# Haar-domain convolution block with norms, depthwise mixing, inverse transform and blur

A Trainium2 kernel in raw Bass, and a series of changes to it. Each change is traced through the code, then its result is given.

Four phases run over 8 images, with DRAM scratch tensors z_d, u_d and y_d between them. phase_conv1 loads x through an 11-slot ring, takes channel statistics on the vector engine, averages them over groups by matmul, folds the scale into w_f, and lets the tensor engine fill three PSUM tensors that the scalar engine evacuates to zt and squares in place. phase_mix applies Gelu, a depthwise 3x3 split between the tensor and vector engines, a per-image norm, two pointwise products and a residual. phase_conv2 expands to four sub-bands, applies Gelu, inverts the transform and adds x; phase_blur normalises, blurs by banded matmuls with a hi/lo split, and adds the residual. Each engine runs its own program, and semaphore thresholds computed from the loop indices order them; several semaphores begin with an increment that stands for buffers free at the start.

## The inputs

The reference program's inputs, by name, type and shape:

~~~text
x: float32 [8, 128, 256, 256]
L0_conv_w_c1: float32 [128, 512]
L0_conv_b_c1: float32 [128]
L0_conv_bn1_g: float32 [128]
L0_conv_bn1_b: float32 [128]
L0_conv_dw_w: float32 [128, 1, 3, 3]
L0_conv_dw_b: float32 [128]
L0_conv_gn_g: float32 [128]
L0_conv_gn_b: float32 [128]
L0_conv_pw1_w: float32 [128, 128]
L0_conv_pw1_b: float32 [128]
L0_conv_pw2_w: float32 [128, 128]
L0_conv_pw2_b: float32 [128]
L0_conv_w_c2: float32 [512, 128]
L0_conv_b_c2: float32 [512]
L0_conv_bn2_g: float32 [512]
L0_conv_bn2_b: float32 [512]
L1_conv_kernel: float32 [4, 4]
~~~

## The kernel

This version passes the check below. Parts that the changes do not touch are left out, as marked.

~~~python
import numpy as np
import concourse.bass as bass
from concourse import mybir
from contextlib import ExitStack
F32 = mybir.dt.float32
F32R = mybir.dt.float32r
BF16 = mybir.dt.bfloat16
ALU = mybir.AluOpType
ACT = mybir.ActivationFunctionType
AX = mybir.AxisListType
B, C, H, W = 8, 128, 256, 256
HW = H * W
H2, W2 = H // 2, W // 2
HW2 = H2 * W2
GRP = 4
NG = C // GRP
EPS = 1e-5
BANK = 512
TAPS = 9
BN_W = 6
V_BC1, V_BN1G, V_BN1B, V_DWB, V_GNG, V_GNB, V_PW1B, V_PW2B = range(8)
V_BC2, V_BN2G, V_BN2B, V_DWW = 8, 12, 16, 20
V_ALL = V_DWW + TAPS
K_ID = 0
K_G4 = K_ID + C
K_GM = K_G4 + C
K_TM = K_GM + NG
K_HM = K_TM + 4 * 128
K_H1 = K_HM + 2 * 4 * 128
K_ALL = K_H1 + W
HALO_ROWS = 3
Q_STEP = 32
HALO_P = 2 * Q_STEP + 4 * HALO_ROWS
# ... lines 34 to 54 left out
    def __init__(self, engine, semaphore, base=0):
        self.engine, self.semaphore, self.base, self.n = engine, semaphore, base, 0
    def link(self, instruction):
        self.n += 1
        instruction.then_inc(self.semaphore, 1)
        self.engine.wait_ge(self.semaphore, self.base + self.n)
def build(nc, x, vec, wc1, pw1, pw2, wc2, kern, halo_k, const, out):
    z_d = nc.dram_tensor("z_scratch", (C, B, HW2), F32, kind="Internal").ap()
    u_d = nc.dram_tensor("u_scratch", (C, B, HW2), F32, kind="Internal").ap()
    y_d = nc.dram_tensor("y_scratch", (B, C, H, W), F32, kind="Internal").ap()
    with ExitStack() as keep:
        def sbk(name, shape, dt=F32):
            return keep.enter_context(nc.sbuf_tensor(name, shape, dt))
        K = sbk("constants", [128, K_ALL])
        V = sbk("vectors", [128, V_ALL])
        KR = sbk("blur_taps", [128, 16])
        HK = sbk("blur_halo_taps", [128, 4])
# ... lines 72 to 85 left out
        sem = lambda name: keep.enter_context(nc.semaphore(name))
# ... lines 87 to 95 left out
NS = 11
AGAIN = 6
LOADS = CH1 + AGAIN
LINKS1 = 5
def conv_position(load):
    return load - AGAIN
def phase_conv1(nc, kp, x, vec, wc1, kern, halo_k, const, z_d):
    K, V, n128 = kp["K"], kp["V"], kp["n128"]
    CW = ROWS1 * W
    ZW = CW // 4
    with ExitStack() as ctx:
        sb = lambda name, shape, dt=F32: ctx.enter_context(nc.sbuf_tensor(name, shape, dt))
        ps = lambda name, shape: ctx.enter_context(nc.psum_tensor(name, shape, F32))
        sem = kp["sem"]
        ring = sb("x_ring", [128, NS, CW])
        stats = sb("x_stats", [128, CH1 * CW // BANK, BN_W])
        w_ph = sb("w_phase", [128, 4, C])
        w_f = sb("w_folded", [128, 4, C])
        zt = sb("z_tile", [128, 2, ZW])
        w_sub = zt[:, 0, 0:4 * C].rearrange("p (s o) -> p s o", o=C)
        t_ab = zt[:, 1, 0:4 * C].rearrange("p (s o) -> p s o", o=C)
        mv = sb("x_mean_var", [128, 2])
        waiter = sb("waiter1", [128, 1])
        d = sb("x_dev", [128, 1])
        ve = sb("x_var_eps", [128, 1])
        rs = sb("x_rstd", [128, 1])
        negb = sb("group_mean_now", [128, 1])
        bias = sb("z_bias", [128, 1])
        zp = [ps(f"z_psum{i}", [128, ZW]) for i in range(3)]
# ... lines 125 to 144 left out
        def chunk_of(load):
            return load if load < CH1 else load - CH1
        @block.sync
        def _(sp):
            n = 0
            for dst, src in ((K[:], const), (V[:], vec), (w_sub, wc1), (kp["KR"][:], kern),
                             (kp["HK"][:], halo_k)):
                sp.dma_start(dst, src).then_inc(s_const, 16)
            with sp.Fori(0, B) as b:
                for load in range(LOADS):
                    before = load - NS
                    if 0 <= before < AGAIN:
                        sp.wait_ge(s_stat, b * CH1 + before + 1)
                    elif before >= 0:
                        sp.wait_ge(s_conv, b * CH1 + CH1 + conv_position(before) + 1)
                    else:
                        sp.wait_ge(s_conv, b * CH1 + conv_position(load + NS) + 1)
                    c0 = chunk_of(load) * CW
                    sp.dma_start(ring[:, load % NS, :],
                                 xv[bass.ds(b, 1), :, c0:c0 + CW].rearrange("b c n -> c (b n)")
                                 ).then_inc(s_x[load % NS], 16)
        @block.gpsimd
        def _(pool):
            pool.memset(kp["neg_half"][:], -0.5).then_inc(s_set, 1)
            pool.memset(n128[:], 1.0 / C).then_inc(s_set, 1)
            pool.memset(kp["quarter"][:], 1.0 / GRP).then_inc(s_set, 1)
            pool.wait_ge(s_set, 3)
            with pool.Fori(0, B) as b:
                pool.wait_ge(s_ve, b + 1)
                nc.gpsimd.tensor_tensor(rs[:], ve[:], kp["neg_half"][:, 0:1], ALU.pow).then_inc(s_rs, 1)
        @block.vector
        def _(dve):
            dve.wait_ge(s_const, 16 * 5)
            pair = w_sub.rearrange("p (a b) o -> p a b o", b=2)
            nc.vector.tensor_tensor(t_ab[:, 0:2, :], pair[:, :, 0, :], pair[:, :, 1, :], ALU.add).then_inc(s_prep, 1)
            nc.vector.tensor_tensor(t_ab[:, 2:4, :], pair[:, :, 0, :], pair[:, :, 1, :], ALU.subtract).then_inc(s_prep, 1)
            dve.wait_ge(s_prep, 2)
            tp = t_ab.rearrange("p (a b) o -> p a b o", b=2)
            wp = w_ph[:].rearrange("p (a b) o -> p a b o", b=2)
            nc.vector.tensor_tensor(wp[:, :, 0, :], tp[:, :, 0, :], tp[:, :, 1, :], ALU.add).then_inc(s_prep, 1)
            nc.vector.tensor_tensor(wp[:, :, 1, :], tp[:, :, 0, :], tp[:, :, 1, :], ALU.subtract).then_inc(s_prep, 1)
            dve.wait_ge(s_prep, 4)
            nc.vector.tensor_scalar(w_ph[:], w_ph[:], 0.5, None, ALU.mult).then_inc(s_prep, 1)
            dve.wait_ge(s_prep, 5)
            with dve.Fori(0, B) as b:
                for c in range(CH1):
                    dve.wait_ge(s_x[c % NS], b * 32 + 16 * (c // NS + 1))
                    for k in range(CW // BANK):
                        ins = nc.vector.bn_stats(stats[:, c * (CW // BANK) + k, :],
                                                 ring[:, c % NS, k * BANK:(k + 1) * BANK])
                    ins.then_inc(s_stat, 1)
                dve.wait_ge(s_stat, b * CH1 + CH1)
                nc.vector.memset(waiter[:], 0.0)
                nc.vector.bn_aggr(mv[:], stats[:].rearrange("p a b -> p (a b)")).then_inc(s_mv, 1)
                dve.wait_ge(s_mv, b * 2 + 1)
                ch = Chain(dve, s_link, b * LINKS1)
                dve.wait_ge(s_avg, b * 2 + 1)
                ch.link(nc.vector.tensor_copy(kp["x_gmean"][:, bass.ds(b, 1)], small[:, 0:1]))
                ch.link(nc.vector.tensor_copy(kp["x_cmean"][:, bass.ds(b, 1)], mv[:, 0:1]))
                ch.link(nc.vector.tensor_tensor(d[:], mv[:, 0:1], small[:, 0:1], ALU.subtract))
                ch.link(nc.vector.scalar_tensor_tensor(d[:], d[:], d[:], mv[:, 1:2], ALU.mult, ALU.add))
                ch.link(nc.vector.tensor_copy(negb[:], small[:, 0:1]))
                nc.vector.tensor_copy(mv[:, 1:2], d[:]).then_inc(s_mv, 1)
                dve.wait_ge(s_avg, b * 2 + 2)
                nc.vector.tensor_scalar(ve[:], small[:, 1:2], EPS, None, ALU.add).then_inc(s_ve, 1)
                dve.wait_ge(s_rs, b + 1)
                nc.vector.tensor_scalar(w_f[:], w_ph[:], rs[:], None, ALU.mult).then_inc(s_fold, 1)
                dve.wait_ge(s_bmm, b + 1)
                dve.wait_ge(s_sq, b * CH1 + 3)
                nc.vector.tensor_scalar(bias[:], small[:, 2:3], -1.0, None, ALU.mult).then_inc(s_bias, 1)
                assert ch.n == LINKS1
        @block.tensor
        def _(pe):
            pe.sem_inc(s_conv, CH1)
            pe.wait_ge(s_const, 16 * 5)
            pe.wait_ge(s_set, 3)
            with pe.Fori(0, B) as b:
                pe.wait_ge(s_mv, b * 2 + 1)
                nc.tensor.matmul(small[:, 0:1], K[:, K_G4:K_G4 + C], mv[:, 0:1], start=True, stop=True).then_inc(s_avg, 1)
                pe.wait_ge(s_mv, b * 2 + 2)
                nc.tensor.matmul(small[:, 1:2], K[:, K_G4:K_G4 + C], mv[:, 1:2], start=True, stop=True).then_inc(s_avg, 1)
                pe.wait_ge(s_fold, b + 1)
                for p in range(4):
                    ins = nc.tensor.matmul(small[:, 2:3], w_f[:, p, :], negb[:], start=(p == 0), stop=(p == 3))
                ins.then_inc(s_bmm, 1)
                for q in range(CH1):
                    load = q + AGAIN
                    pe.wait_ge(s_x[load % NS], b * 32 + 16 * (load // NS + 1))
                    pe.wait_ge(s_sq, b * CH1 + max(q, 2) + 1)
                    px = ring[:, load % NS, :].rearrange("c (i a j e) -> c a e i j", a=2, e=2, j=W2)
                    for half in range(2):
                        rows = slice(half * 4, half * 4 + 4)
                        for p in range(4):
                            ins = nc.tensor.matmul(zp[q % 3][:, half * BANK:(half + 1) * BANK],
                                                   w_f[:, p, :], px[:, p // 2, p % 2, rows, :],
                                                   start=(p == 0), stop=(p == 3))
                    ins.then_inc(s_conv, 1)
        @block.scalar
        def _(act):
            zv = z_d.rearrange("c b n -> b c n")
            act.sem_inc(s_sq, 3)
            for i in range(2):
                act.sem_inc(s_zst[i], 16)
            with act.Fori(0, B) as b:
                act.wait_ge(s_bias, b + 1)
                for q in range(CH1):
                    act.wait_ge(s_conv, b * CH1 + CH1 + q + 1)
                    act.wait_ge(s_zst[q % 2], b * 16 * (CH1 // 2) + 16 * (q // 2 + 1))
                    nc.scalar.activation(zt[:, q % 2, :], zp[q % 3][:], ACT.Identity, bias=bias[:],
                                         accum_out=kp["z_sum"][:, bass.ds(b * CH1 + q, 1)]).then_inc(s_evac, 1)
                    act.wait_ge(s_evac, b * CH1 + q + 1)
                    nc.scalar.activation(zp[q % 3][:], zp[q % 3][:], ACT.Square, bias=bias[:],
                                         accum_out=kp["z_sq"][:, bass.ds(b * CH1 + q, 1)]).then_inc(s_sq, 1)
                    chunk = chunk_of(q + AGAIN)
                    act.dma_start(zv[bass.ds(b, 1), :, chunk * ZW:(chunk + 1) * ZW].rearrange("b c n -> c (b n)"),
                                  zt[:, q % 2, :]).then_inc(s_zst[q % 2], 16)
            for i in range(2):
                act.wait_ge(s_zst[i], 16 + 16 * B * CH1 // 2)
R2 = BANK // W2
STEPS = H2 // R2
PE_TAPS = 5
LINKS_LN = 6
def phase_mix(nc, kp, pw1, pw2, z_d, u_d):
    K, V, n128, neg_half = kp["K"], kp["V"], kp["n128"], kp["neg_half"]
    gram = kp["gram"]
    DVE_TAPS = TAPS - PE_TAPS
    with ExitStack() as ctx:
        sb = lambda name, shape, dt=F32: ctx.enter_context(nc.sbuf_tensor(name, shape, dt))
        ps = lambda name, shape: ctx.enter_context(nc.psum_tensor(name, shape, F32))
# ... lines 274 to 285 left out
        mv = sb("o_mean_var", [128, 2])
        waiter = sb("waiter2", [128, 1])
        t = sb("small_columns", [128, 8])
        bn1_a = sb("bn1_scale", [128, 1])
# ... lines 290 to 325 left out
        def tap(k, j):
            kh, kw = k // 3, k % 3
            return plane[:, j * R2 + kh:j * R2 + kh + R2, kw:kw + W2]
        def rows_of(j):
            return plane[:, 1 + j * R2:1 + (j + 1) * R2, 1:1 + W2]
        @block.sync
        def _(sp):
            sp.dma_start(w1[:], pw1).then_inc(s_w, 16)
            sp.dma_start(w2[:], pw2).then_inc(s_w, 16)
            with sp.Fori(0, B) as b:
                for j in range(STEPS):
                    sp.wait_ge(s_h, b * (STEPS + 1) + j + 1)
                    sp.dma_start(z_in[:, j % 4, :],
                                 zv[bass.ds(b, 1), :, j * BANK:(j + 1) * BANK].rearrange("b c n -> c (b n)")
                                 ).then_inc(s_z[j % 4], 16)
                for j in range(STEPS):
                    sp.wait_ge(s_u, b * STEPS + j + 1)
                    sp.dma_start(uv[bass.ds(b, 1), :, j * BANK:(j + 1) * BANK].rearrange("b c n -> c (b n)"),
                                 u_t[:, j % 4, :]).then_inc(s_ust[j % 4], 16)
            for i in range(4):
                sp.wait_ge(s_ust[i], 16 + 16 * B * STEPS // 4)
        @block.gpsimd
        def _(pool):
            pool.memset(plane[:].rearrange("p a b -> p (a b)"), 0.0).then_inc(s_zero, 1)
            pool.memset(u_tr[:, :, :, C:C + 1], 1.0).then_inc(s_zero, 1)
            pool.wait_ge(s_pow, 1)
            nc.gpsimd.tensor_tensor(t[:, 3:4], t[:, 2:3], neg_half[:, 0:1], ALU.pow).then_inc(s_rs, 1)
            with pool.Fori(0, B) as b:
                pool.wait_ge(s_pow, b + 2)
                nc.gpsimd.tensor_tensor(t[:, 3:4], t[:, 2:3], neg_half[:, 0:1], ALU.pow).then_inc(s_rs, 1)
        @block.vector
        def _(dve):
            N = float(B * HW2)
# ... lines 359 to 367 left out
            lk.link(nc.vector.tensor_tensor(t[:, 6:7], V[:, V_BC1:V_BC1 + 1], t[:, 5:6], ALU.subtract))
            dve.wait_ge(s_rs, 1)
            lk.link(nc.vector.tensor_tensor(bn1_a[:], t[:, 3:4], V[:, V_BN1G:V_BN1G + 1], ALU.mult))
            nc.vector.scalar_tensor_tensor(bn1_d[:], t[:, 6:7], bn1_a[:], V[:, V_BN1B:V_BN1B + 1],
                                           ALU.mult, ALU.add).then_inc(s_bn1, 1)
            for k in range(PE_TAPS):
                nc.vector.tensor_scalar(diag[:, k, :], K[:, K_ID:K_ID + C], V[:, V_DWW + k:V_DWW + k + 1],
                                        None, ALU.mult).then_inc(s_bn1, 1)
            dve.wait_ge(s_w, 32)
            for i in range(4):
                dve.sem_inc(s_ust[i], 16)
            with dve.Fori(0, B) as b:
                taps = Chain(dve, s_lk_tap, b * STEPS * DVE_TAPS)
                for j in range(STEPS):
                    dve.wait_ge(s_dw, b * STEPS + j + 1)
                    for n, k in enumerate(range(PE_TAPS, TAPS)):
                        ins = nc.vector.scalar_tensor_tensor(
# ... lines 385 to 391 left out
                dve.wait_ge(s_o, (b + 1) * STEPS)
                nc.vector.memset(waiter[:], 0.0)
                ln.link(nc.vector.bn_aggr(mv[:], bst[:].rearrange("p a b -> p (a b)")))
                nc.vector.tensor_tensor(t[:, 0:1], mv[:, 0:1], V[:, V_DWB:V_DWB + 1], ALU.add).then_inc(s_lnm, 1)
# ... lines 396 to 401 left out
                dve.wait_ge(s_lna, b * 2 + 2)
                nc.vector.tensor_scalar(t[:, 2:3], small[:, 1:2], EPS, None, ALU.add).then_inc(s_pow, 1)
                dve.wait_ge(s_rs, b + 2)
                ln.link(nc.vector.tensor_tensor(t[:, 6:7], t[:, 3:4], V[:, V_GNG:V_GNG + 1], ALU.mult))
                ln.link(nc.vector.tensor_scalar(w1f[:], w1[:], t[:, 6:7], None, ALU.mult))
                nc.vector.scalar_tensor_tensor(t[:, 7:8], t[:, 5:6], t[:, 6:7], V[:, V_GNB:V_GNB + 1],
                                               ALU.mult, ALU.add).then_inc(s_ln, 1)
                dve.wait_ge(s_lnb, b + 1)
                nc.vector.tensor_tensor(b1[:], small[:, 2:3], V[:, V_PW1B:V_PW1B + 1], ALU.add).then_inc(s_b1, 1)
                for j in range(STEPS):
                    dve.wait_ge(s_p2, b * STEPS + j + 1)
                    dve.wait_ge(s_ust[j % 4], b * 16 * (STEPS // 4) + 16 * (j // 4 + 1))
                    if j >= 4:
                        dve.wait_ge(s_tr, b * STEPS + j - 3)
                    nc.vector.scalar_tensor_tensor(
                        u_t[:, j % 4, :].rearrange("p (r c) -> p r c", c=W2),
                        p2_p[:].rearrange("p (r c) -> p r c", c=W2), V[:, V_PW2B:V_PW2B + 1],
                        rows_of(j), ALU.add, ALU.add).then_inc(s_u, 1)
                dve.wait_ge(s_gm, (b + 1) * STEPS)
                ln.link(nc.vector.tensor_tensor(gram[:], gram[:], g_p[:, 0:C + 1], ALU.add))
                assert ln.n == LINKS_LN
        @block.tensor
        def _(pe):
            pe.wait_ge(s_bn1, 1 + PE_TAPS)
            pe.wait_ge(s_w, 32)
            pe.wait_ge(s_zero, 2)
            with pe.Fori(0, B) as b:
                for j in range(STEPS):
                    pe.wait_ge(s_h, 4 + b * (STEPS + 1) + j + 2)
                    if j >= 2:
                        pe.wait_ge(s_lk_tap, b * STEPS * DVE_TAPS + (j - 2) * DVE_TAPS + 1)
                    for k in range(PE_TAPS):
                        ins = nc.tensor.matmul(dw_p[j % 2][:], diag[:, k, :], tap(k, j),
                                               start=(k == 0), stop=(k == PE_TAPS - 1))
                    ins.then_inc(s_dw, 1)
                pe.wait_ge(s_lnm, b * 2 + 1)
                nc.tensor.matmul(small[:, 0:1], n128[:], t[:, 0:1], start=True, stop=True).then_inc(s_lna, 1)
                pe.wait_ge(s_lnm, b * 2 + 2)
                nc.tensor.matmul(small[:, 1:2], n128[:], t[:, 1:2], start=True, stop=True).then_inc(s_lna, 1)
                pe.wait_ge(s_ln, b + 1)
                nc.tensor.matmul(small[:, 2:3], w1[:], t[:, 7:8], start=True, stop=True).then_inc(s_lnb, 1)
                def pw1_step(j):
                    if j >= 2:
                        pe.wait_ge(s_g1, b * STEPS + j - 1)
                    nc.tensor.matmul(p1_p[j % 2][:], w1f[:], o_buf[:, j, :], start=True, stop=True).then_inc(s_p1, 1)
                def pw2_step(j):
                    pe.wait_ge(s_g1, b * STEPS + j + 1)
                    if j >= 1:
                        pe.wait_ge(s_u, b * STEPS + j)
                    nc.tensor.matmul(p2_p[:], w2[:], v_t[:, j % 2, :], start=True, stop=True).then_inc(s_p2, 1)
                def transpose_step(j):
                    pe.wait_ge(s_u, b * STEPS + j + 1)
                    if j >= 2:
                        pe.wait_ge(s_ut, b * STEPS + j - 1)
                    for q in range(4):
                        ins = nc.tensor.transpose(tr_p[j % 2][:, q * C:(q + 1) * C],
                                                  u_t[:, j % 4, q * C:(q + 1) * C], K[:, K_ID:K_ID + C])
                    ins.then_inc(s_tr, 1)
# ... lines 460 to 475 left out
        @block.scalar
        def _(act):
            act.sem_inc(s_h, 4)
            act.wait_ge(s_bn1, 1)
            act.wait_ge(s_zero, 2)
            with act.Fori(0, B) as b:
                for j in range(STEPS):
                    act.wait_ge(s_z[j % 4], b * 16 * (STEPS // 4) + 16 * (j // 4 + 1))
                    nc.scalar.activation(rows_of(j), z_in[:, j % 4, :].rearrange("p (r c) -> p r c", c=W2),
                                         ACT.Gelu, scale=bn1_a[:], bias=bn1_d[:]).then_inc(s_h, 1)
                act.wait_ge(s_h, 4 + b * (STEPS + 1) + STEPS)
                act.sem_inc(s_h, 1)
                act.wait_ge(s_b1, b + 1)
                def evacuate(j):
                    act.wait_ge(s_tr, b * STEPS + j + 1)
                    if j >= 2:
                        act.wait_ge(s_gm, b * STEPS + j - 1)
                    nc.scalar.activation(u_tr[:, j % 2, :, 0:C], tr_p[j % 2][:].rearrange("p (q c) -> p q c", c=C),
                                         ACT.Copy).then_inc(s_ut, 1)
                for j in range(STEPS):
                    act.wait_ge(s_p1, b * STEPS + j + 1)
                    if j >= 2:
                        act.wait_ge(s_p2, b * STEPS + j - 1)
                    nc.scalar.activation(v_t[:, j % 2, :], p1_p[j % 2][:], ACT.Gelu, bias=b1[:]).then_inc(s_g1, 1)
                    if j >= 1:
                        evacuate(j - 1)
                evacuate(STEPS - 1)
ROWS3 = 16
UNITS3 = H // ROWS3
UW = ROWS3 * W // 4
def phase_conv2(nc, kp, wc2, x, u_d, y_d):
    K, V, neg_half, gram = kp["K"], kp["V"], kp["neg_half"], kp["gram"]
    bn2_a, bn2_d = kp["bn2_a"], kp["bn2_d"]
    with ExitStack() as ctx:
        sb = lambda name, shape, dt=F32: ctx.enter_context(nc.sbuf_tensor(name, shape, dt))
        ps = lambda name, shape: ctx.enter_context(nc.psum_tensor(name, shape, F32))
# ... lines 512 to 543 left out
        yv = y_d.rearrange("b c h w -> b c (h w)")
        XW = ROWS3 * W
        block = ctx.enter_context(nc.Block())
        @block.sync
        def _(sp):
            sp.dma_start(w[:], wc2).then_inc(s_w, 16)
            for i in range(4):
                sp.sem_inc(s_yst[i], 16)
            with sp.Fori(0, B) as b:
                for k in range(UNITS3):
                    i = k % 4
                    sp.wait_ge(s_mm, b * 2 * UNITS3 + 2 * k + 2)
                    sp.dma_start(u_t[:, i, :], uv[bass.ds(b, 1), :, k * UW:(k + 1) * UW].rearrange("b c n -> c (b n)")
                                 ).then_inc(s_u[i], 16)
                    sp.wait_ge(s_yst[i], b * 16 * (UNITS3 // 4) + 16 * (k // 4 + 1))
                    sp.dma_start(x_t[:, i, :], xv[bass.ds(b, 1), :, k * XW:(k + 1) * XW].rearrange("b c n -> c (b n)")
                                 ).then_inc(s_x[i], 16)
        @block.gpsimd
        def _(pool):
            pool.wait_ge(s_v, 5)
            nc.gpsimd.tensor_tensor(t4[:, 2, :], t4[:, 1, :], neg_half[:, 0:4], ALU.pow).then_inc(s_rs, 1)
            pool.sem_inc(s_bf, 2)
            with pool.Fori(0, B) as b:
                for k in range(UNITS3):
                    pool.wait_ge(s_ge, b * 2 * UNITS3 + 2 * k + 4)
                    pool.wait_ge(s_y, b * UNITS3 + k + 1)
                    gp = g_t[:, k % 2].rearrange("p (a b) n -> p a b n", b=2)
                    nc.gpsimd.tensor_tensor(s_t[:, k % 2, 0:2, :], gp[:, :, 0, :], gp[:, :, 1, :], ALU.add)
                    nc.gpsimd.tensor_tensor(s_t[:, k % 2, 2:4, :], gp[:, :, 0, :], gp[:, :, 1, :],
                                            ALU.subtract).then_inc(s_bf, 1)
        @block.vector
        def _(dve):
            N = float(B * HW2)
            lk = Chain(dve, s_lk)
            dve.sem_inc(s_y, 2)
            lk.link(nc.vector.memset(ones[:], 1.0))
            lk.link(nc.vector.tensor_scalar(neg_gm[:], kp["x_gmean"][:], -1.0, None, ALU.mult))
            nc.vector.tensor_scalar(mean_u[:], gram[:, C:C + 1], 1.0 / N, None, ALU.mult).then_inc(s_v, 1)
            dve.wait_ge(s_p, 1)
            nc.vector.tensor_copy(mean_row[:], cp[0][0:1, 0, 0:C]).then_inc(s_v, 1)
            dve.wait_ge(s_p, 2)
            nc.vector.scalar_tensor_tensor(cov[:], gram[:, 0:C], 1.0 / N, cp[0][:, 1, 0:C],
                                           ALU.mult, ALU.subtract).then_inc(s_v, 1)
            dve.wait_ge(s_p, 3)
            nc.vector.tensor_tensor(prod[:], w[:], cp[0][:, 2, :], ALU.mult).then_inc(s_v, 1)
            dve.wait_ge(s_p, 4)
            b2 = V[:, V_BC2:V_BC2 + 4]
            lk.link(nc.vector.tensor_tensor(t4[:, 0, :], cp[0][:, 3, 0:4], b2, ALU.add))
            nc.vector.tensor_scalar(t4[:, 1, :], cp[0][:, 3, 4:8], EPS, None, ALU.add).then_inc(s_v, 1)
            lk.link(nc.vector.tensor_tensor(t4[:, 3, :], b2, t4[:, 0, :], ALU.subtract))
            dve.wait_ge(s_rs, 1)
            lk.link(nc.vector.tensor_tensor(bn2_a[:], t4[:, 2, :], V[:, V_BN2G:V_BN2G + 4], ALU.mult))
            lk.link(nc.vector.tensor_tensor(t4[:, 4, :], t4[:, 3, :], bn2_a[:], ALU.mult))
            nc.vector.tensor_tensor(bn2_d[:], t4[:, 4, :], V[:, V_BN2B:V_BN2B + 4], ALU.add).then_inc(s_bn2, 1)
            with dve.Fori(0, B) as b:
                for k in range(UNITS3):
                    i = k % 4
                    dve.wait_ge(s_bf, b * UNITS3 + k + 3)
                    dve.wait_ge(s_x[i], b * 16 * (UNITS3 // 4) + 16 * (k // 4 + 1))
                    xp = x_t[:, i, :].rearrange("c (i a j e) -> c a e i j", a=2, e=2, j=W2)
                    sums = s_t[:, k % 2].rearrange("c s (i j) -> c s i j", j=W2)
                    for a in range(2):
                        for e in range(2):
                            ins = nc.vector.scalar_tensor_tensor(xp[:, a, e], sums[:, 2 * a], 0.5, xp[:, a, e],
                                                                 ALU.mult, ALU.add)
                    ins.then_inc(s_half, 1)
                    dve.wait_ge(s_half, b * UNITS3 + k + 1)
                    for a in range(2):
                        for e in range(2):
                            ins = nc.vector.scalar_tensor_tensor(xp[:, a, e], sums[:, 2 * a + 1], (0.5, -0.5)[e],
                                                                 xp[:, a, e], ALU.mult, ALU.add)
                    ins.then_inc(s_y, 1)
        @block.tensor
        def _(pe):
            pe.sem_inc(s_mm, 8)
            pe.wait_ge(s_w, 16)
            pe.wait_ge(s_v, 1)
            nc.tensor.matmul(cp[0][0:1, 0, 0:C], mean_u[:], K[:, K_ID:K_ID + C], start=True, stop=True).then_inc(s_p, 1)
            pe.wait_ge(s_v, 2)
            nc.tensor.matmul(cp[0][:, 1, 0:C], mean_row[:], mean_row[:], start=True, stop=True).then_inc(s_p, 1)
            pe.wait_ge(s_v, 3)
            nc.tensor.matmul(cp[0][:, 2, :], cov[:], w[:], start=True, stop=True).then_inc(s_p, 1)
            pe.wait_ge(s_v, 4)
            for s in range(4):
                nc.tensor.matmul(cp[0][:, 3, s:s + 1], w[:, s * C:(s + 1) * C], mean_u[:], start=True, stop=True)
                ins = nc.tensor.matmul(cp[0][:, 3, 4 + s:5 + s], prod[:, s * C:(s + 1) * C], ones[:], start=True, stop=True)
            ins.then_inc(s_p, 1)
            pe.wait_ge(s_bn2, 1)
            with pe.Fori(0, B) as b:
                for k in range(UNITS3):
                    i = k % 4
                    pe.wait_ge(s_u[i], b * 16 * (UNITS3 // 4) + 16 * (k // 4 + 1))
                    for h in range(2):
                        pe.wait_ge(s_ge, b * 2 * UNITS3 + 2 * k + h + 1)
                        for s in range(4):
                            ins = nc.tensor.matmul(cp[h][:, s, :], w[:, s * C:(s + 1) * C],
                                                   u_t[:, i, h * BANK:(h + 1) * BANK], start=True, stop=True)
                        ins.then_inc(s_mm, 1)
        @block.scalar
        def _(act):
            act.sem_inc(s_ge, 2)
            act.wait_ge(s_bn2, 1)
            with act.Fori(0, B) as b:
                def finish(k):
                    i = k % 4
                    act.wait_ge(s_y, b * UNITS3 + k + 3)
                    nc.scalar.activation(junk[:], x_t[:, i, :], ACT.Square, bias=neg_gm[:, bass.ds(b, 1)],
                                         accum_out=kp["y_sq"][:, bass.ds(b, 1), k]).then_inc(s_sq, 1)
                    act.wait_ge(s_sq, b * UNITS3 + k + 1)
                    act.dma_start(yv[bass.ds(b, 1), :, k * XW:(k + 1) * XW].rearrange("b c n -> c (b n)"),
                                  x_t[:, i, :]).then_inc(s_yst[i], 16)
                for k in range(UNITS3):
                    act.wait_ge(s_bf, b * UNITS3 + k + 1)
                    for h in range(2):
                        act.wait_ge(s_mm, b * 2 * UNITS3 + 2 * k + h + 9)
                        for s in range(4):
                            more = {"accum_out": kp["ll_sum"][:, bass.ds(b, 1), 2 * k + h]} if s == 0 else {}
                            ins = nc.scalar.activation(g_t[:, k % 2, s, h * BANK:(h + 1) * BANK], cp[h][:, s, :],
                                                       ACT.Gelu, scale=bn2_a[:, s:s + 1], bias=bn2_d[:, s:s + 1], **more)
                        ins.then_inc(s_ge, 1)
                    if k >= 1:
                        finish(k - 1)
                finish(UNITS3 - 1)
            for i in range(4):
                act.wait_ge(s_yst[i], 16 + 16 * B * UNITS3 // 4)
PADW = W + 4
BODY4 = 8
UNITS4 = B * NG
HCH = 16
def phase_blur(nc, kp, y_d, out):
    K, neg_half = kp["K"], kp["neg_half"]
    nm_b, rs_b = kp["nm_b"], kp["rs_b"]
    LAST = UNITS4 // BODY4 - 1
    with ExitStack() as ctx:
        sb = lambda name, shape, dt=F32: ctx.enter_context(nc.sbuf_tensor(name, shape, dt))
        ps = lambda name, shape: ctx.enter_context(nc.psum_tensor(name, shape, F32))
# ... lines 680 to 715 left out
        def load(sp, n, slot):
            for t in range(2):
                sp.dma_start(y_t[:, slot, t], yv[bass.ds(n * GRP, GRP), t * 128:(t + 1) * 128, :].rearrange(
                    "c p w -> p c w")).then_inc(s_in[slot], 16)
# ... lines 720 to 728 left out
        def _(sp):
            for n in range(4):
                load(sp, n, n)
            sp.wait_ge(s_set, 4)
            load_halo(sp, 0, 0)
            load_halo(sp, 1, 1)
            def body(it, last):
                for i in range(BODY4):
                    n = it * BODY4 + i
                    sp.wait_ge(s_o, n * 2 + 2)
                    for t in range(2):
                        sp.dma_start(ov[bass.ds(n * GRP, GRP), t * 128:(t + 1) * 128, :].rearrange("c p w -> p c w"),
                                     o_t[:, i % 2, t]).then_inc(s_st[i % 2], 16)
                    if not (last and i >= 4):
                        load(sp, n + 4, i % 4)
                    if i % 4 == 1 and not last:
                        sp.wait_ge(s_hlo, it * 2 + i // 4 + 1)
                        load_halo(sp, it * 2 + i // 4 + 2, i // 4)
            with sp.Fori(0, LAST) as it:
                body(it, False)
            body(LAST, True)
            for i in range(2):
                sp.wait_ge(s_st[i], 32 + 32 * UNITS4 // 2)
        @block.gpsimd
        def _(pool):
            pool.memset(y_hi[:].bitcast(F32), 0.0).then_inc(s_set, 1)
            pool.memset(y_lo[:].bitcast(F32), 0.0).then_inc(s_set, 1)
            pool.memset(halo[:], 0.0).then_inc(s_set, 1)
            pool.memset(one_img[:], 0.0).then_inc(s_set, 1)
            pool.wait_ge(s_set, 4)
            pool.memset(one_img[:, 2:2 + W], 1.0).then_inc(s_set, 1)
            pool.wait_ge(s_v, 3)
            nc.gpsimd.tensor_tensor(st[:, 6, :], st[:, 5, :], neg_half[:, 0:B], ALU.pow).then_inc(s_rs, 1)
            def halo_rest(q, slot):
                pool.wait_ge(s_hhi, q + 1)
                part = slice(Q_STEP, Q_STEP + 4 * HALO_ROWS)
                nc.gpsimd.tensor_tensor(halo_r[part, slot], halo[part, slot], halo_r[part, slot].bitcast(F32),
                                        ALU.subtract).then_inc(s_hlo, 1)
                pool.wait_ge(s_hlo, q + 1)
            pool.wait_ge(s_rs, 1)
            halo_rest(0, 0)
            def body(it, last):
                for i in range(BODY4):
                    pool.wait_ge(s_hi, it * BODY4 + i + 1)
                    nc.gpsimd.tensor_tensor(
                        y_lo[:, i % 2, :, 2:2 + W], y_t[:, i % 4].rearrange("p t c w -> p (t c) w"),
                        y_hi[:, i % 2, :, 2:2 + W].bitcast(F32), ALU.subtract).then_inc(s_lo, 1)
                    if i % 4 == 2 and not (last and i > 4):
                        pool.wait_ge(s_lo, it * BODY4 + i + 1)
                        halo_rest(it * 2 + i // 4 + 1, (i // 4 + 1) % 2)
            with pool.Fori(0, LAST) as it:
                body(it, False)
            body(LAST, True)
        @block.scalar
        def _(act):
            def split_halo(loaded, slot):
                act.wait_ge(s_hin[slot], loaded)
                nc.scalar.activation(halo_r[:, slot], halo[:, slot], ACT.Copy).then_inc(s_hhi, 1)
            act.wait_ge(s_set, 3)
            split_halo(12 * 16, 0)
            def body(it, last):
                for i in range(BODY4):
                    n = it * BODY4 + i
                    act.wait_ge(s_in[i % 4], it * 64 + 32 * (i // 4 + 1))
                    act.wait_ge(s_mm, n * 2 + 6)
                    nc.scalar.activation(y_hi[:, i % 2, :, 2:2 + W], y_t[:, i % 4].rearrange("p t c w -> p (t c) w"),
                                         ACT.Copy).then_inc(s_hi, 1)
                    if i % 4 == 2 and not (last and i > 4):
                        nxt = i // 4 + 1
                        split_halo((it + nxt // 2 + 1) * (12 * 16), nxt % 2)
            with act.Fori(0, LAST) as it:
                body(it, False)
            body(LAST, True)
        @block.vector
        def _(dve):
            lk = Chain(dve, s_lk)
            NCH = float(HW)
# ... lines 806 to 817 left out
            lk.link(nc.vector.tensor_scalar(st[:, 7, :], st[:, 7, :], -1.0, None, ALU.mult))
            dve.wait_ge(s_rs, 1)
            for b in range(B):
                for j, col in enumerate((7, 6)):
                    ins = nc.vector.tensor_scalar(spread[:, j, b, :], K[:, K_GM:K_GM + NG], st[:, col, b:b + 1],
                                                  None, ALU.mult)
            ins.then_inc(s_v, 1)
            dve.wait_ge(s_p, 2)
            lk.link(nc.vector.tensor_copy(nm_b[:].rearrange("p b g -> p (b g)"), small[:, 512:512 + B * NG]))
            lk.link(nc.vector.tensor_copy(rs_b[:].rearrange("p b g -> p (b g)"), small[:, 512 + B * NG:512 + 2 * B * NG]))
            for kw in range(4):
                for kh in range(4):
                    mask = K[:, K_TM + kh * 128:K_TM + (kh + 1) * 128]
                    scalar = kp["KR"][:, kh * 4 + kw:kh * 4 + kw + 1]
                    if kh == 0:
                        lk.link(nc.vector.tensor_scalar(band[:, kw, :], mask, scalar, None, ALU.mult))
# ... lines 834 to 850 left out
                                    ALU.subtract).then_inc(s_v, 1)
            dve.wait_ge(s_p, 3)
            for t in range(2):
                ins = nc.vector.tensor_copy(field[:, t, :], yp[1 + t][:, 0, :])
            ins.then_inc(s_ready, 1)
            dve.wait_ge(s_ready, 1)
            for i in range(2):
                dve.sem_inc(s_st[i], 32)
            def body(it, last):
                for i in range(BODY4):
                    n = it * BODY4 + i
                    col = n
                    for t in range(2):
                        dve.wait_ge(s_mm, n * 2 + t + 9)
                        if t == 0:
                            dve.wait_ge(s_st[i % 2], it * (32 * BODY4 // 2) + 32 * (i // 2 + 1))
                        res = o_t[:, i % 2, t]
                        nc.vector.scalar_tensor_tensor(
                            res, field[:, t:t + 1, :].to_broadcast([128, GRP, W]),
                            nm_b[:].rearrange("p b g -> p (b g)")[:, bass.ds(col, 1)],
                            yp[2 * (i % 2) + t][:], ALU.mult, ALU.add).then_inc(s_ev, 1)
                        dve.wait_ge(s_ev, n * 2 + t + 5)
                        nc.vector.scalar_tensor_tensor(
                            res, res, rs_b[:].rearrange("p b g -> p (b g)")[:, bass.ds(col, 1)],
                            y_t[:, i % 4, t], ALU.mult, ALU.add).then_inc(s_o, 1)
# ... lines 876 to 879 left out
        def _(pe):
            pe.sem_inc(s_mm, 8)
            small = yp[0][:].rearrange("p c w -> p (c w)")
            pe.wait_ge(s_v, 2)
            nc.tensor.matmul(small[:, 0:2 * B], K[:, K_G4:K_G4 + C], st[:, 2:4, :].rearrange("p a b -> p (a b)"),
                             start=True, stop=True).then_inc(s_p, 1)
            pe.wait_ge(s_v, 4)
            nc.tensor.matmul(small[:, 512:512 + 2 * B * NG], kp["quarter"][:], spread[:].rearrange("p j b g -> p (j b g)"),
                             start=True, stop=True).then_inc(s_p, 1)
            pe.wait_ge(s_v, 5)
            pe.wait_ge(s_set, 5)
            for t in range(2):
                for kw in range(4):
                    nc.tensor.matmul(yp[1 + t][:, 0, :], band[:, kw, :], one_img[:, kw:kw + W],
                                     start=(kw == 0), stop=False)
                ins = nc.tensor.matmul(yp[1 + t][:, 0, :], cross[0:4 * HALO_ROWS, t, :],
                                       K[0:4 * HALO_ROWS, K_H1:K_H1 + W], start=False, stop=True)
            ins.then_inc(s_p, 1)
            pe.sem_inc(s_ev, 4)
            pe.wait_ge(s_ready, 1)
            def body(it, last):
                for i in range(BODY4):
                    n = it * BODY4 + i
                    pe.wait_ge(s_lo, n + 1)
                    if i % 4 == 0:
                        pe.wait_ge(s_hlo, it * 2 + i // 4 + 1)
                    for t in range(2):
                        pe.wait_ge(s_ev, n * 2 + t + 1)
                        dst = [yp[2 * (i % 2) + t][:, 2 * c:2 * c + 2, :] for c in range(2)]
                        src = lambda y, c, kw: y[:, i % 2, t * GRP + 2 * c:t * GRP + 2 * c + 2, kw:kw + W]
                        for kw in range(4):
                            for wt, y in ((band_hi, y_hi), (band_hi, y_lo), (band_lo, y_hi)):
                                for c in range(2):
                                    nc.tensor.matmul(dst[c], wt[:, kw, :], src(y, c, kw),
                                                     start=(kw == 0 and wt is band_hi and y is y_hi), stop=False)
                        for c in range(2):
                            ch = (i % 4) * GRP + 2 * c
                            ins = nc.tensor.matmul(dst[c], cross_r[0:HALO_P, t, :],
                                                   halo_r[:, i // 4, ch:ch + 2, :], start=False, stop=True)
                        ins.then_inc(s_mm, 1)
            with pe.Fori(0, LAST) as it:
                body(it, False)
            body(LAST, True)
def kernel(x, L0_conv_w_c1, L0_conv_b_c1, L0_conv_bn1_g, L0_conv_bn1_b, L0_conv_dw_w, L0_conv_dw_b,
# ... lines 924 to 927 left out
    def a(v):
        return np.asarray(v)
# ... lines 930 to 955 left out
    args = [nc.dram_tensor(k, v.shape, mybir.dt.from_np(v.dtype), kind="ExternalInput").ap()
            for k, v in arrays.items()]
    out = nc.dram_tensor("out", (B, C, H, W), F32, kind="ExternalOutput").ap()
# ... lines 959 to 962 left out
~~~

## The check

Each version is built for the chip and then run in the instruction-level simulator with its race detector on. The run must end, and the outputs must be finite and agree with the reference within bounds. A version can fail by a data race (a PSUM bank conflict among them), a semaphore race, a deadlock, NaN or inf, wrong values, a read of memory that it has not written, or a refusal by the build. The simulator fills memory that was never written with NaN and refuses most reads of bytes that still belong to an earlier tile.

## Change 1, to the kernel above

~~~diff
--- before.py
+++ after.py
@@ -210,7 +210,7 @@
                 dve.wait_ge(s_rs, b + 1)
                 nc.vector.tensor_scalar(w_f[:], w_ph[:], rs[:], None, ALU.mult).then_inc(s_fold, 1)
                 dve.wait_ge(s_bmm, b + 1)
-                dve.wait_ge(s_sq, b * CH1 + 3)
+                dve.wait_ge(s_sq, b * CH1)
                 nc.vector.tensor_scalar(bias[:], small[:, 2:3], -1.0, None, ALU.mult).then_inc(s_bias, 1)
                 assert ch.n == LINKS1
         @block.tensor
@@ -230,7 +230,10 @@
                 for q in range(CH1):
                     load = q + AGAIN
                     pe.wait_ge(s_x[load % NS], b * 32 + 16 * (load // NS + 1))
-                    pe.wait_ge(s_sq, b * CH1 + max(q, 2) + 1)
+                    if q >= 3:
+                        pe.wait_ge(s_sq, b * CH1 + q - 2)
+                    else:
+                        pe.wait_ge(s_sq, b * CH1)
                     px = ring[:, load % NS, :].rearrange("c (i a j e) -> c a e i j", a=2, e=2, j=W2)
                     for half in range(2):
                         rows = slice(half * 4, half * 4 + 4)
@@ -242,14 +245,11 @@
         @block.scalar
         def _(act):
             zv = z_d.rearrange("c b n -> b c n")
-            act.sem_inc(s_sq, 3)
-            for i in range(2):
-                act.sem_inc(s_zst[i], 16)
             with act.Fori(0, B) as b:
                 act.wait_ge(s_bias, b + 1)
                 for q in range(CH1):
                     act.wait_ge(s_conv, b * CH1 + CH1 + q + 1)
-                    act.wait_ge(s_zst[q % 2], b * 16 * (CH1 // 2) + 16 * (q // 2 + 1))
+                    act.wait_ge(s_zst[q % 2], b * 16 * (CH1 // 2) + 16 * (q // 2))
                     nc.scalar.activation(zt[:, q % 2, :], zp[q % 3][:], ACT.Identity, bias=bias[:],
                                          accum_out=kp["z_sum"][:, bass.ds(b * CH1 + q, 1)]).then_inc(s_evac, 1)
                     act.wait_ge(s_evac, b * CH1 + q + 1)
@@ -259,7 +259,7 @@
                     act.dma_start(zv[bass.ds(b, 1), :, chunk * ZW:(chunk + 1) * ZW].rearrange("b c n -> c (b n)"),
                                   zt[:, q % 2, :]).then_inc(s_zst[q % 2], 16)
             for i in range(2):
-                act.wait_ge(s_zst[i], 16 + 16 * B * CH1 // 2)
+                act.wait_ge(s_zst[i], 16 * B * CH1 // 2)
 R2 = BANK // W2
 STEPS = H2 // R2
 PE_TAPS = 5
@@ -343,7 +343,7 @@
                     sp.dma_start(uv[bass.ds(b, 1), :, j * BANK:(j + 1) * BANK].rearrange("b c n -> c (b n)"),
                                  u_t[:, j % 4, :]).then_inc(s_ust[j % 4], 16)
             for i in range(4):
-                sp.wait_ge(s_ust[i], 16 + 16 * B * STEPS // 4)
+                sp.wait_ge(s_ust[i], 16 * B * STEPS // 4)
         @block.gpsimd
         def _(pool):
             pool.memset(plane[:].rearrange("p a b -> p (a b)"), 0.0).then_inc(s_zero, 1)
@@ -374,8 +374,6 @@
                 nc.vector.tensor_scalar(diag[:, k, :], K[:, K_ID:K_ID + C], V[:, V_DWW + k:V_DWW + k + 1],
                                         None, ALU.mult).then_inc(s_bn1, 1)
             dve.wait_ge(s_w, 32)
-            for i in range(4):
-                dve.sem_inc(s_ust[i], 16)
             with dve.Fori(0, B) as b:
                 taps = Chain(dve, s_lk_tap, b * STEPS * DVE_TAPS)
                 for j in range(STEPS):
@@ -410,7 +408,7 @@
                 nc.vector.tensor_tensor(b1[:], small[:, 2:3], V[:, V_PW1B:V_PW1B + 1], ALU.add).then_inc(s_b1, 1)
                 for j in range(STEPS):
                     dve.wait_ge(s_p2, b * STEPS + j + 1)
-                    dve.wait_ge(s_ust[j % 4], b * 16 * (STEPS // 4) + 16 * (j // 4 + 1))
+                    dve.wait_ge(s_ust[j % 4], b * 16 * (STEPS // 4) + 16 * (j // 4))
                     if j >= 4:
                         dve.wait_ge(s_tr, b * STEPS + j - 3)
                     nc.vector.scalar_tensor_tensor(
@@ -430,6 +428,8 @@
                     pe.wait_ge(s_h, 4 + b * (STEPS + 1) + j + 2)
                     if j >= 2:
                         pe.wait_ge(s_lk_tap, b * STEPS * DVE_TAPS + (j - 2) * DVE_TAPS + 1)
+                    else:
+                        pe.wait_ge(s_lk_tap, b * STEPS * DVE_TAPS)
                     for k in range(PE_TAPS):
                         ins = nc.tensor.matmul(dw_p[j % 2][:], diag[:, k, :], tap(k, j),
                                                start=(k == 0), stop=(k == PE_TAPS - 1))
@@ -547,15 +547,13 @@
         @block.sync
         def _(sp):
             sp.dma_start(w[:], wc2).then_inc(s_w, 16)
-            for i in range(4):
-                sp.sem_inc(s_yst[i], 16)
             with sp.Fori(0, B) as b:
                 for k in range(UNITS3):
                     i = k % 4
                     sp.wait_ge(s_mm, b * 2 * UNITS3 + 2 * k + 2)
                     sp.dma_start(u_t[:, i, :], uv[bass.ds(b, 1), :, k * UW:(k + 1) * UW].rearrange("b c n -> c (b n)")
                                  ).then_inc(s_u[i], 16)
-                    sp.wait_ge(s_yst[i], b * 16 * (UNITS3 // 4) + 16 * (k // 4 + 1))
+                    sp.wait_ge(s_yst[i], b * 16 * (UNITS3 // 4) + 16 * (k // 4))
                     sp.dma_start(x_t[:, i, :], xv[bass.ds(b, 1), :, k * XW:(k + 1) * XW].rearrange("b c n -> c (b n)")
                                  ).then_inc(s_x[i], 16)
         @block.gpsimd
@@ -665,7 +663,7 @@
                         finish(k - 1)
                 finish(UNITS3 - 1)
             for i in range(4):
-                act.wait_ge(s_yst[i], 16 + 16 * B * UNITS3 // 4)
+                act.wait_ge(s_yst[i], 16 * B * UNITS3 // 4)
 PADW = W + 4
 BODY4 = 8
 UNITS4 = B * NG
@@ -748,7 +746,7 @@
                 body(it, False)
             body(LAST, True)
             for i in range(2):
-                sp.wait_ge(s_st[i], 32 + 32 * UNITS4 // 2)
+                sp.wait_ge(s_st[i], 32 * UNITS4 // 2)
         @block.gpsimd
         def _(pool):
             pool.memset(y_hi[:].bitcast(F32), 0.0).then_inc(s_set, 1)
@@ -854,8 +852,6 @@
                 ins = nc.vector.tensor_copy(field[:, t, :], yp[1 + t][:, 0, :])
             ins.then_inc(s_ready, 1)
             dve.wait_ge(s_ready, 1)
-            for i in range(2):
-                dve.sem_inc(s_st[i], 32)
             def body(it, last):
                 for i in range(BODY4):
                     n = it * BODY4 + i
@@ -863,7 +859,7 @@
                     for t in range(2):
                         dve.wait_ge(s_mm, n * 2 + t + 9)
                         if t == 0:
-                            dve.wait_ge(s_st[i % 2], it * (32 * BODY4 // 2) + 32 * (i // 2 + 1))
+                            dve.wait_ge(s_st[i % 2], it * (32 * BODY4 // 2) + 32 * (i // 2))
                         res = o_t[:, i % 2, t]
                         nc.vector.scalar_tensor_tensor(
                             res, field[:, t:t + 1, :].to_broadcast([128, GRP, W]),
~~~

The change drops the starting increments of s_sq, s_zst, s_ust, s_yst and s_st, lowers the waits on them, and adds an s_lk_tap wait for the first two steps of each image. Two things are to be checked: whether every wait on those five semaphores still names the same completed work, and whether the new s_lk_tap threshold is reached by taps that the vector engine issues earlier.

CH1 is 16: 22 loads over 11 slots give the `b * 32` on s_x. s_sq began at 3, so `b * CH1 + 3` meant 16b finished Squares; it now begins at 0 and `b * CH1` means the same. For the matmuls, `max(q, 2) + 1` less 3 is 0 up to q = 2 and q - 2 from q = 3, which are the two new branches.

s_zst, s_ust and s_yst lose 16 at the start and 16 in each threshold; s_st loses 32 in both. Before u_t slot j % 4 is written, 8b + j // 4 stores have used it, and 16 times that is awaited. The final waits equal the totals: 1,024 for s_zst and s_ust, 512 for s_yst, 4,096 for s_st.

`Chain.link` adds 1 per tap, with a base of `b * STEPS * DVE_TAPS`, 128 per image. At j = 0 and 1 the tensor engine asks for 128b, taps of earlier images only. In image b - 1 it already waited for s_ln to reach b, which the vector engine raises after that image's taps. The threshold is met on arrival.

Verdict: it passes the check.

Result: the version passed the check.

## Change 2, to the kernel above

~~~diff
--- before.py
+++ after.py
@@ -230,7 +230,7 @@
                 for q in range(CH1):
                     load = q + AGAIN
                     pe.wait_ge(s_x[load % NS], b * 32 + 16 * (load // NS + 1))
-                    pe.wait_ge(s_sq, b * CH1 + max(q, 2) + 1)
+                    pe.wait_ge(s_sq, b * CH1 + q + 1)
                     px = ring[:, load % NS, :].rearrange("c (i a j e) -> c a e i j", a=2, e=2, j=W2)
                     for half in range(2):
                         rows = slice(half * 4, half * 4 + 4)
~~~

The change replaces `max(q, 2) + 1` by `q + 1` in the tensor engine's s_sq wait before the conv1 matmuls. Two things are to be checked: whether the matmuls at q = 0 of an image write zp[0] only after the previous image's last Square on it has finished, and whether zp[1] and zp[2] are likewise free at q = 1 and q = 2.

`act.sem_inc(s_sq, 3)` starts the count at 3, and each Square adds 1, 16 per image. At q = 0 of image b the new threshold is 16b + 1, met by 16b - 2 finished Squares. Those of chunks 14 and 15 of image b - 1 may be open. Chunk 15 uses zp[15 % 3], zp[0], which the matmuls at q = 0 overwrite.

The other waits on the way are s_mv, s_fold and s_x. The vector engine's `dve.wait_ge(s_sq, b * CH1 + 3)` stands after the fold, in front of bias, and the chunk loop does not wait on s_bias. The loads behind s_x wait on s_stat and s_conv. So in image 1 the matmul and the in-place Square on zp[0] are unordered. The Trainium skill's PSUM page says that two engines in one bank and quadrant at once raise a collision and corrupt data.

At q = 1 the count proves chunk 14, and zp[1] was last used by chunk 13. At q = 2 it proves chunk 15, and zp[2] was last used by chunk 14. Only zp[0] is unprotected.

Verdict: it fails with a data race.

Result: the version failed with a data race.

~~~text
PsumBankConflict: PSUM bank conflict (core 0): PE WRITE(z_psum0) and the earlier Activation WRITE(z_psum0) both use PSUM bank 0, partitions 0-31, and nothing orders them: the earlier instruction is Activation instruction #47 and engine PE is only synchronized with Activation instructions through #41. Two engines may not access one 2048-byte PSUM bank within the same 32-partition quadrant at the same time, reads included and whether or not their bytes overlap (here partitions 0-127 on Activation and 0-127 on PE): the bank is one single-ported RAM per partition and the hardware does not arbitrate. On trn2 the NEFF runs to completion and NRT reports TRAINIUM_NC_ERROR_TYPE_PSUM_COLLISION (NRT_EXEC_COMPLETED_WITH_ERR, code 1004), a colliding read can return corrupted data and a colliding Activation or DVE write is mostly dropped; measured for every pairing of a PE write, an Activation read or write and a DVE read or write in one block, clean across quadrants and across banks. Order the two with a semaphore wait, or put them on different banks. (neuron-cc's scheduler fences such pairs, in a pass concourse does not run; Tile serializes the accesses to each PSUM bank.)
[cut]
~~~

## Change 3, on top of change 1

~~~diff
--- before.py
+++ after.py
@@ -114,8 +114,8 @@
         zt = sb("z_tile", [128, 2, ZW])
         w_sub = zt[:, 0, 0:4 * C].rearrange("p (s o) -> p s o", o=C)
         t_ab = zt[:, 1, 0:4 * C].rearrange("p (s o) -> p s o", o=C)
+        junk = sb("junk1", [128, ZW], BF16)
         mv = sb("x_mean_var", [128, 2])
-        waiter = sb("waiter1", [128, 1])
         d = sb("x_dev", [128, 1])
         ve = sb("x_var_eps", [128, 1])
         rs = sb("x_rstd", [128, 1])
@@ -194,7 +194,6 @@
                                                  ring[:, c % NS, k * BANK:(k + 1) * BANK])
                     ins.then_inc(s_stat, 1)
                 dve.wait_ge(s_stat, b * CH1 + CH1)
-                nc.vector.memset(waiter[:], 0.0)
                 nc.vector.bn_aggr(mv[:], stats[:].rearrange("p a b -> p (a b)")).then_inc(s_mv, 1)
                 dve.wait_ge(s_mv, b * 2 + 1)
                 ch = Chain(dve, s_link, b * LINKS1)
@@ -446,8 +445,7 @@
                     nc.tensor.matmul(p1_p[j % 2][:], w1f[:], o_buf[:, j, :], start=True, stop=True).then_inc(s_p1, 1)
                 def pw2_step(j):
                     pe.wait_ge(s_g1, b * STEPS + j + 1)
-                    if j >= 1:
-                        pe.wait_ge(s_u, b * STEPS + j)
+                    pe.wait_ge(s_u, b * STEPS + j)
                     nc.tensor.matmul(p2_p[:], w2[:], v_t[:, j % 2, :], start=True, stop=True).then_inc(s_p2, 1)
                 def transpose_step(j):
                     pe.wait_ge(s_u, b * STEPS + j + 1)
@@ -479,6 +477,7 @@
             act.wait_ge(s_bn1, 1)
             act.wait_ge(s_zero, 2)
             with act.Fori(0, B) as b:
+                act.wait_ge(s_u, b * STEPS)
                 for j in range(STEPS):
                     act.wait_ge(s_z[j % 4], b * 16 * (STEPS // 4) + 16 * (j // 4 + 1))
                     nc.scalar.activation(rows_of(j), z_in[:, j % 4, :].rearrange("p (r c) -> p r c", c=W2),
~~~

The change adds an SBUF tensor junk to phase_conv1, removes waiter and its memset, makes pw2_step's s_u wait unconditional, and adds an s_u wait to the scalar engine's image loop. Two things are to be checked: whether bn_aggr reads stats only after every bn_stats write has landed, and whether both s_u thresholds are reached without the engines waiting on each other in a circle.

Each chunk issues 8 bn_stats, and the last carries `ins.then_inc(s_stat, 1)`, so an image adds CH1. Only the vector engine raises s_stat, and `dve.wait_ge(s_stat, b * CH1 + CH1)` still stands before bn_aggr. The Trainium skill's VectorE page names a semaphore as enough for a same-engine read after write; the memset was a second guard. The queue is first-in first-out, so the last bn_stats closes the earlier ones. waiter had no reader, and no instruction touches junk.

In phase_mix the u_t writes raise s_u 32 times per image. At pw2_step(0) of image b the threshold is 32b. The tensor engine has by then waited for s_ln at b + 1, which the vector engine raises after image b - 1's u_t loop, so the count is there.

The scalar engine's new wait also asks for 32b. Its preceding `evacuate(STEPS - 1)` waited for s_tr at 32b, and the last transpose_step of that image waited for s_u at 32b. Both thresholds are met before their waits are reached, and are 0 at b = 0, so no circle can close.

Verdict: it passes the check.

Result: the version passed the check.

## Change 4, on top of change 3

~~~diff
--- before.py
+++ after.py
@@ -114,8 +114,8 @@
         zt = sb("z_tile", [128, 2, ZW])
         w_sub = zt[:, 0, 0:4 * C].rearrange("p (s o) -> p s o", o=C)
         t_ab = zt[:, 1, 0:4 * C].rearrange("p (s o) -> p s o", o=C)
-        junk = sb("junk1", [128, ZW], BF16)
         mv = sb("x_mean_var", [128, 2])
+        waiter = sb("waiter1", [128, 1])
         d = sb("x_dev", [128, 1])
         ve = sb("x_var_eps", [128, 1])
         rs = sb("x_rstd", [128, 1])
@@ -194,6 +194,7 @@
                                                  ring[:, c % NS, k * BANK:(k + 1) * BANK])
                     ins.then_inc(s_stat, 1)
                 dve.wait_ge(s_stat, b * CH1 + CH1)
+                nc.vector.memset(waiter[:], 0.0)
                 nc.vector.bn_aggr(mv[:], stats[:].rearrange("p a b -> p (a b)")).then_inc(s_mv, 1)
                 dve.wait_ge(s_mv, b * 2 + 1)
                 ch = Chain(dve, s_link, b * LINKS1)
@@ -438,7 +439,7 @@
                 pe.wait_ge(s_lnm, b * 2 + 2)
                 nc.tensor.matmul(small[:, 1:2], n128[:], t[:, 1:2], start=True, stop=True).then_inc(s_lna, 1)
                 pe.wait_ge(s_ln, b + 1)
-                nc.tensor.matmul(small[:, 2:3], w1[:], t[:, 7:8], start=True, stop=True).then_inc(s_lnb, 1)
+                nc.tensor.matmul(small[:, 2:3], w1f[:], t[:, 7:8], start=True, stop=True).then_inc(s_lnb, 1)
                 def pw1_step(j):
                     if j >= 2:
                         pe.wait_ge(s_g1, b * STEPS + j - 1)
~~~

The change replaces junk by waiter and its memset in phase_conv1, and passes w1f instead of w1 to the matmul that fills small[:, 2:3]. Two things are to be checked: whether w1f is complete when the s_ln wait lets that matmul read it, and whether the scale in t[:, 6:7] enters the product with t[:, 7:8] exactly once.

w1f is written by `ln.link(nc.vector.tensor_scalar(w1f[:], w1[:], t[:, 6:7], None, ALU.mult))`, and link makes the vector engine wait for that write's own increment. Only then does it issue the instruction that writes t[:, 7:8] and raises s_ln. The tensor engine reads both after `pe.wait_ge(s_ln, b + 1)`, so w1f is complete. The waiter memset has no reader and leaves bn_aggr behind its s_stat wait.

t[:, 6:7] is the rstd in t[:, 3:4] times the norm's gain. pw1_step multiplies the raw o_buf by w1f, so the scale reaches the data once there. The shift t[:, 7:8] is t[:, 5:6] * t[:, 6:7] plus V_GNB, with the scale already inside. Its product therefore needs plain w1.

With w1f, small[:, 2:3] sums w1 * t6 * (t5 * t6 + GNB): t5 carries the scale squared, and GNB carries a scale it must not have. b1 adds this to every hidden channel before the second Gelu of every image, and the difference passes through w2 and the residual into the output.

Verdict: it gives wrong values.

Result: the version gave wrong values.

~~~text
output 0 (8, 128, 256, 256): relative error 4.164e-02 (under 2e-2 is asked for); farthest at (5, 102, 253, 197): 2.78548264503479 for 1.8575962781906128
~~~

## Change 5, to the kernel above

~~~diff
--- before.py
+++ after.py
@@ -446,8 +446,7 @@
                     nc.tensor.matmul(p1_p[j % 2][:], w1f[:], o_buf[:, j, :], start=True, stop=True).then_inc(s_p1, 1)
                 def pw2_step(j):
                     pe.wait_ge(s_g1, b * STEPS + j + 1)
-                    if j >= 1:
-                        pe.wait_ge(s_u, b * STEPS + j)
+                    pe.wait_ge(s_u, b * STEPS + j)
                     nc.tensor.matmul(p2_p[:], w2[:], v_t[:, j % 2, :], start=True, stop=True).then_inc(s_p2, 1)
                 def transpose_step(j):
                     pe.wait_ge(s_u, b * STEPS + j + 1)
@@ -479,6 +478,7 @@
             act.wait_ge(s_bn1, 1)
             act.wait_ge(s_zero, 2)
             with act.Fori(0, B) as b:
+                act.wait_ge(s_u, b * STEPS)
                 for j in range(STEPS):
                     act.wait_ge(s_z[j % 4], b * 16 * (STEPS // 4) + 16 * (j // 4 + 1))
                     nc.scalar.activation(rows_of(j), z_in[:, j % 4, :].rearrange("p (r c) -> p r c", c=W2),
~~~

The change makes pw2_step's s_u wait unconditional and adds an s_u wait at the head of the scalar engine's image loop in phase_mix. Two things are to be checked: whether the vector engine can bring s_u to b * STEPS without work that the scalar engine does after this wait, and whether p2_p is free whenever pw2_step(0) writes it.

STEPS is 32, and each u_t write raises s_u by 1. To reach 32b the vector engine must finish the u_t loop of image b - 1, which waits on s_p2, s_ust and s_tr. s_p2 comes from pw2_step, fed by that image's s_g1, which the scalar engine raised inside image b - 1. s_ust comes from stores of that image and earlier ones, s_tr from its transposes. None of these needs a Gelu of image b.

The count is in fact present on arrival. The scalar engine ended image b - 1 with `evacuate(STEPS - 1)`, which waited for s_tr at 32b, and the transpose_step behind that last increment waited for s_u at 32b. At b = 0 the threshold is 0.

p2_p is a single buffer, read by the vector engine's u_t write, whose completion raises s_u. pw2_step(j) now waits for 32b + j, so at j = 0 all 32 reads of the previous image are finished. The tensor engine had also waited for s_ln at b + 1, raised by the vector engine after that loop, so this wait cannot hold it up.

Verdict: it passes the check.

Result: the version passed the check.
